# A change to a kernel

A Trainium2 kernel in raw Bass. Each change is traced through the code before it is run; then its result is given, and at the end why.

## The inputs

From the reference program:

~~~python
kernel_name = 'mk_xattn_ffn_d1_seqx_r8_f685d3'
~~~

The reference program's inputs, by name, type and shape:

~~~text
x: float32 [4, 256, 256]
ctx_512: float32 [4, 256, 64]
L0_xattn_Wq: float32 [64, 64]
L0_xattn_Wk: float32 [64, 64]
L0_xattn_gamma_raw: float32 []
L0_ffn_gate_w: float32 [8, 256]
L0_ffn_w1: float32 [8, 128, 256]
L0_ffn_w2: float32 [8, 256, 128]
L0_ffn_w3: float32 [8, 128, 256]
L0_ffn_ws1: float32 [128, 256]
L0_ffn_ws2: float32 [256, 128]
L0_ffn_ws3: float32 [128, 256]
~~~

## The kernel

This version passes the check below. Parts that the changes do not touch are left out, as marked.

~~~python
import concourse.bass as bass
from concourse import mybir
from contextlib import ExitStack
F32 = mybir.dt.float32
F32R = mybir.dt.float32r
I32 = mybir.dt.int32
ALU = mybir.AluOpType
ACT = mybir.ActivationFunctionType
AXIS = mybir.AxisListType
P = 128
B = 4
LAST = B - 1
N = 256
D = 256
DC = 64
HEADS = 4
T = N // P
KD = D // P
E = 8
INTER = 128
TOPK = int(N * 0.3)
SIM_SCALE = 1.0 / (float(DC // HEADS) ** 0.5 * HEADS)
LOWEST = -3.0e38
ROUNDS = (TOPK + 7) // 8
WINDOW = 16
AIM = TOPK - WINDOW // 2 - 1
FIRST_PIVOT = 0.6
DENSITY = 118.0
SECOND_STEP = 0.8
STEP = 0.5 / DENSITY
STEP2 = STEP * SECOND_STEP
BIAS = float(N - 2 * AIM)
FILL = 6
SLOTS = 1 + E // 2
HIT_COL = 128
def experts_of(slot):
    return [0] if slot == 0 else [2 * slot - 1, 2 * slot]
def attention_ffn(nc, x, ctxT, wqkT, gamma, gateT, w1t, w3t, w2t, ws1t, ws3t, ws2t, out):
    es = ExitStack()
    with es:
        def sb(name, shape, dt=F32):
            return es.enter_context(nc.sbuf_tensor(name, shape, dt))
        def pb(name):
            return es.enter_context(nc.psum_tensor(name, [P, 512], F32))
        def sem(name):
            return es.enter_context(nc.semaphore(name))
        gates = [nc.dram_tensor(f"gates_{b}", (2, P, T, E // 2), F32).ap() for b in range(B)]
# ... lines 48 to 62 left out
        plus_half = sb("plus_half", [P, T])
        above = sb("above", [P, T, WINDOW])
# ... lines 65 to 72 left out
        mv0 = [sb(f"mv0_{b}", [P, T, 2]) for b in range(B)]
        dev = [sb(f"dev_{b}", [P, T]) for b in range(B)]
        step = [sb(f"step_{b}", [P, T]) for b in range(B)]
# ... lines 76 to 78 left out
        neg_base = [sb(f"neg_base_{b}", [P, T]) for b in range(B)]
        pivot_base = [sb(f"pivot_base_{b}", [P, T]) for b in range(B)]
        pivot_part = [sb(f"pivot_part_{b}", [P, T]) for b in range(B)]
        var0 = [sb(f"var0_{b}", [P, T]) for b in range(B)]
        mean1 = sb("mean1", [P, T])
        neg_pivot = [[sb(f"neg_pivot_{b}_{i}", [P, T]) for i in range(2)] for b in range(B)]
        sides = [[sb(f"sides_{i}_{t}", [P, N]) for t in range(T)] for i in range(2)]
        balance = [[sb(f"balance_{b}_{i}", [P, T]) for i in range(2)] for b in range(B)]
        pivot = [sb(f"pivot_{b}", [P, T]) for b in range(B)]
        first_delta = sb("first_delta", [P, T])
        count = sb("count", [P, T])
        not_over = sb("not_over", [P, T])
        not_under = sb("not_under", [P, T])
        score_sum = sb("score_sum", [P, T])
        score_sq = sb("score_sq", [P, T])
        mean_sq = sb("mean_sq", [P, T])
        squares = [sb(f"squares{t}", [P, N]) for t in range(T)]
        over = sb("over", [P, T, N])
        near = sb("near", [P, T, WINDOW])
        hit = sb("hit", [P, T])
        hits = sb("hits", [1, 1], I32)
        kth_pick = sb("kth_pick", [P, T, WINDOW])
        kth = sb("kth", [P, T])
        sig = [sb(f"sig_{b}", [P, T, N]) for b in range(B)]
        masked = sb("masked", [P, T, N])
# ... lines 104 to 151 left out
        ps_first = [ps_c, ps_y]
# ... lines 153 to 161 left out
        dve_self = sem("dve_self")
# ... lines 163 to 166 left out
        above_ready = sem("above_ready")
# ... lines 168 to 179 left out
        first_sim = sem("first_sim")
        first_stats = sem("first_stats")
        sim_ready = sem("sim_ready")
        sim_copied = sem("sim_copied")
        tanh_ready = sem("tanh_ready")
        sig_ready = sem("sig_ready")
        sums_ready = sem("sums_ready")
        stats0_ready = sem("stats0_ready")
        dev0_ready = sem("dev0_ready")
        pivot0_ready = sem("pivot0_ready")
        balance0_ready = sem("balance0_ready")
        pivot1_ready = sem("pivot1_ready")
        part_ready = sem("part_ready")
        balance1_ready = sem("balance1_ready")
        pivot_ready = sem("pivot_ready")
        count_ready = sem("count_ready")
        kth_ready = sem("kth_ready")
        hit_ready = sem("hit_ready")
        hits_ready = sem("hits_ready")
        hits_taken = sem("hits_taken")
        fallback = [sem(f"fallback{b}") for b in range(B)]
# ... lines 201 to 203 left out
        masked_ready = sem("masked_ready")
# ... lines 205 to 234 left out
        def index(b, s):
            return SLOTS * b + s
        def gated(b, s):
            return 4 * b + s
        def width(s):
            return N * len(experts_of(s))
# ... lines 241 to 266 left out
            def store(b):
                sp.wait_ge(fin_ready, T * (b + 1))
                sp.dma_start(out[b].rearrange("(t p) d -> p t d", p=P), fin[b % 2][:, :, :]).then_inc(out_done, 16)
            def store_tile(b, t):
                sp.wait_ge(fin_ready, T * b + t + 1)
                sp.dma_start(out[b, t * P:(t + 1) * P, :], fin[b % 2][:, t, :]).then_inc(out_done, 16)
# ... lines 273 to 280 left out
        def _(pool):
            done = [0]
            def link(ins):
                done[0] += 1
                ins.then_inc(pool_self, 1)
                pool.wait_ge(pool_self, done[0])
            def lower_up(s, a):
                e = slice(experts_of(s)[0], experts_of(s)[-1] + 1)
                pool.wait_ge(up_hi_ready, 2 * s + a + 1)
                nc.gpsimd.tensor_tensor(up_lo[:, e, a], up_raw[:, e, a], up_hi[:, e, a].bitcast(F32),
                                        ALU.subtract).then_inc(up_lo_ready, 1)
            def lower_down(s):
                ps = experts_of(s)
                a, z_ = ps[0], ps[-1] + 1
                pool.wait_ge(dn_hi_ready, s + 1)
                nc.gpsimd.tensor_tensor(dn_lo[:, a:z_], dn_raw[:, a:z_], dn_hi[:, a:z_].bitcast(F32),
                                        ALU.subtract).then_inc(dn_lo_ready, 1)
            def lower_gate():
                pool.wait_ge(gate_hi, 1)
                nc.gpsimd.tensor_tensor(gate_r[:, :, 1, :], gate_sb[:, :, :], gate_r[:, :, 0, :].bitcast(F32),
                                        ALU.subtract).then_inc(gate_ready, 1)
            def norm1(b):
                pool.wait_ge(stats1_ready, b + 1)
                link(nc.gpsimd.tensor_scalar(var1[:, :], mv1[b][:, :, 1], 1e-5, None, ALU.add))
                link(nc.gpsimd.tensor_tensor(rs1[:, :], var1[:, :], minus_half[:, :], ALU.pow))
                if b == 0:
                    pool.wait_ge(gamma_ready, 1)
                link(nc.gpsimd.tensor_scalar(c1[:, :], rs1[:, :], g_rest[:, 0:1], None, ALU.mult))
                nc.gpsimd.tensor_scalar(sc1[b][:, :], c1[:, :], 1.0, None, ALU.add)
                link(nc.gpsimd.tensor_tensor(mc1[:, :], mv1[b][:, :, 0], c1[:, :], ALU.mult))
                nc.gpsimd.tensor_scalar(bi1[b][:, :], mc1[:, :], -1.0, None, ALU.mult).then_inc(scale1_ready, 1)
            def deviation0():
                pool.wait_ge(stats0_ready, 1)
                link(nc.gpsimd.tensor_tensor(dev[0][:, :], mv0[0][:, :, 1], plus_half[:, :], ALU.pow))
                nc.gpsimd.tensor_scalar(step[0][:, :], dev[0][:, :], 1.0 / DENSITY, None, ALU.mult).then_inc(dev0_ready, 1)
            def steps(b):
                if b == 1:
                    pool.wait_ge(sums_ready, 1)
                    link(nc.gpsimd.tensor_scalar(mean1[:, :], score_sum[:, :], 1.0 / N, None, ALU.mult))
                    link(nc.gpsimd.tensor_tensor(mean_sq[:, :], mean1[:, :], mean1[:, :], ALU.mult))
                    link(nc.gpsimd.tensor_tensor(var0[b][:, :], score_sq[:, :], mean_sq[:, :], ALU.subtract))
                    var, mean = var0[b][:, :], mean1[:, :]
                else:
                    pool.wait_ge(stats0_ready, b)
                    var, mean = mv0[b][:, :, 1], mv0[b][:, :, 0]
                link(nc.gpsimd.tensor_tensor(dev[b][:, :], var, plus_half[:, :], ALU.pow))
                for i, k in enumerate((-FIRST_PIVOT, -FIRST_PIVOT - STEP * BIAS, FIRST_PIVOT + (STEP + STEP2) * BIAS)):
                    nc.gpsimd.tensor_scalar(offset[b][i][:, :], dev[b][:, :], k, None, ALU.mult).then_inc(pool_self, 1)
                    done[0] += 1
                for k, dst in ((STEP, step[b]), (-STEP, neg_step[b]), (STEP2, step2[b])):
                    nc.gpsimd.tensor_scalar(dst[:, :], dev[b][:, :], k, None, ALU.mult)
                pool.wait_ge(pool_self, done[0])
                for i, (dst, op) in enumerate(((neg_pivot[b][0], ALU.subtract), (neg_base[b], ALU.subtract),
                                               (pivot_base[b], ALU.add))):
                    last = nc.gpsimd.tensor_tensor(dst[:, :], offset[b][i][:, :], mean, op)
                last.then_inc(pivot0_ready, 1)
            def find_hits(b):
                pool.wait_ge(count_ready, b + 1)
                nc.gpsimd.tensor_scalar(not_over[:, :], count[:, :], float(TOPK - 1), None, ALU.is_le)
                link(nc.gpsimd.tensor_scalar(not_under[:, :], count[:, :], float(TOPK - WINDOW), None, ALU.is_ge))
                if b >= 1:
                    pool.wait_ge(hits_ready, b)
                nc.gpsimd.tensor_tensor(hit[:, :], not_over[:, :], not_under[:, :], ALU.mult).then_inc(hit_ready, 1)
            def add_masked(b):
                pool.wait_ge(norm1_done, b + 1)
                pool.wait_ge(masked_ready, T * (b + 1))
                nc.gpsimd.tensor_tensor(base[:, :, :], ln1[:, :, :], masked[:, :, :],
                                        ALU.add).then_inc(base_ready, 1)
            def norm2(b):
                pool.wait_ge(stats2_ready, b + 1)
                link(nc.gpsimd.tensor_scalar(var2[:, :], mv2[:, :, 1], 1e-5, None, ALU.add))
                if b == 0:
                    nc.gpsimd.tensor_tensor(rs2[:, :], var2[:, :], minus_half[:, :], ALU.pow).then_inc(rs2_ready, 1)
                else:
                    link(nc.gpsimd.tensor_tensor(rs2[:, :], var2[:, :], minus_half[:, :], ALU.pow))
                    link(nc.gpsimd.tensor_tensor(mrs2[:, :], mv2[:, :, 0], rs2[:, :], ALU.mult))
                    nc.gpsimd.tensor_scalar(nb2[:, :], mrs2[:, :], -1.0, None, ALU.mult).then_inc(rs2_ready, 1)
            def gate(b, s):
                i, k = index(b, s), gated(b, s) - 1
                pool.wait_ge(prod_ready, i + 1)
                pool.wait_ge(weights_in[(s - 1) // 2], 16 * (b + 1))
                if k >= 2:
                    pool.wait_ge(glo_ready, k - 1)
                w = weights[(s - 1) // 2][:, :].rearrange("p (q t e) -> p e t q", q=P, t=T)
                e = 2 * ((s - 1) % 2)
                nc.gpsimd.tensor_tensor(gc[k % 2][:, :].rearrange("p (n t q) -> p n t q", n=2, t=T),
                                        prod[s][:, :].rearrange("p (n t q) -> p n t q", n=2, t=T),
                                        w[:, e:e + 2], ALU.mult).then_inc(gc_ready, 1)
            def make_ones():
                nc.gpsimd.memset(ones[:, :], 1.0).then_inc(ones_ready, 1)
            def make_halves():
                nc.gpsimd.memset(plus_half[:, :], 0.5).then_inc(pool_self, 1)
                nc.gpsimd.memset(minus_half[:, :], -0.5).then_inc(pool_self, 1)
                done[0] += 2
                pool.wait_ge(pool_self, done[0])
            def make_ident():
                nc.gpsimd.memset(ident[:, :], 0.0).then_inc(ident_ready, 1)
                pool.wait_ge(ident_ready, 1)
                nc.gpsimd.affine_select(out=ident[:, :], in_=ident[:, :], compare_op=ALU.not_equal, fill=1.0, base=0,
                                        pattern=[[-1, P]], channel_multiplier=1).then_inc(ident_ready, 1)
            def make_ranks():
                nc.gpsimd.iota(above[:, :, :], pattern=[[0, T], [-1, WINDOW]], base=TOPK - 1, channel_multiplier=0,
                               allow_small_or_imprecise_dtypes=True).then_inc(above_ready, 1)
            def make_routing_consts():
                nc.gpsimd.memset(lgx[:, :, :], LOWEST)
                nc.gpsimd.memset(take[:, :, :], LOWEST).then_inc(consts_ready, 1)
            make_ones()
            make_halves()
            make_ident()
            make_ranks()
            make_routing_consts()
            lower_gate()
            deviation0()
            norm1(0)
            find_hits(0)
            lower_up(0, 0)
            lower_up(0, 1)
            steps(1)
            lower_up(1, 0)
            lower_up(1, 1)
            lower_up(2, 0)
            lower_up(2, 1)
            norm2(0)
# ... lines 404 to 443 left out
        def _(act):
# ... lines 445 to 448 left out
            def upper_up(s, a):
                e = slice(experts_of(s)[0], experts_of(s)[-1] + 1)
                act.wait_ge(w_in[s], 48)
                nc.scalar.activation(up_hi[:, e, a], up_raw[:, e, a], ACT.Copy).then_inc(up_hi_ready, 1)
            def upper_down(s):
                ps = experts_of(s)
                a, z_ = ps[0], ps[-1] + 1
                act.wait_ge(w_in[s], 48)
                nc.scalar.activation(dn_hi[:, a:z_], dn_raw[:, a:z_], ACT.Copy).then_inc(dn_hi_ready, 1)
            def copy_q0():
                act.wait_ge(qk_ready, 1)
                nc.scalar.activation(qkT[0][0:DC, 0, :], ps_qk[0][0:DC, 0:N], ACT.Copy).then_inc(qk_copied, 1)
            def tanh_first():
                for t in range(T):
                    act.wait_ge(first_stats, t + 1)
                    last = nc.scalar.activation(sig[0][:, t, :], ps_first[t][:, 0:N], ACT.Tanh, scale=SIM_SCALE / 2)
                last.then_inc(tanh_ready, 1)
            def copy_qk(b):
                act.wait_ge(qk_ready, b + 1)
                for a in range(2):
                    nc.scalar.activation(qkT[b][0:DC, a, :], ps_qk[b][a * DC:(a + 1) * DC, 0:N], ACT.Copy)\
                        .then_inc(qk_copied, 1)
            def copy_scores(b):
                v = ps_sim[b][:, :].rearrange("p (t n) -> p t n", t=T)
                act.wait_ge(sim_ready, b)
                for t in range(T):
                    nc.scalar.activation(scores[b][:, t, :], v[:, t, :], ACT.Copy).then_inc(sim_copied, 1)
                nc.scalar.activation(sig[b][:, :, :], v, ACT.Tanh, scale=SIM_SCALE / 2).then_inc(tanh_ready, 1)
# ... lines 477 to 487 left out
            def sigmoid(b):
                act.wait_ge(tanh_ready, b + 1)
                if b == 0:
                    act.wait_ge(gamma_ready, 1)
                nc.scalar.activation(sig[b][:, :, :], sig[b][:, :, :], ACT.Identity, bias=g_quarter[:, 0:1],
                                     scale=g_quarter[:, 0:1]).then_inc(sig_ready, 1)
            def normed1(b):
                act.wait_ge(scale1_ready, b + 1)
# ... lines 496 to 504 left out
            def first_balance(b):
                act.wait_ge(pivot0_ready, b)
                if b >= 2:
                    act.wait_ge(balance0_ready, T * (b - 1))
                for t in range(T):
                    nc.scalar.activation(sides[0][t][:, :], scores[b][:, t, :], ACT.Sign,
                                         bias=neg_pivot[b][0][:, t:t + 1],
                                         accum_out=balance[b][0][:, t:t + 1]).then_inc(balance0_ready, 1)
            def second_balance(b):
                if b >= 2:
# ... lines 515 to 523 left out
                for t in range(T):
                    act.wait_ge(pivot1_ready, T * (b - 1) + t + 1)
                    nc.scalar.activation(sides[1][t][:, :], scores[b][:, t, :], ACT.Sign,
                                         bias=neg_pivot[b][1][:, t:t + 1],
                                         accum_out=balance[b][1][:, t:t + 1]).then_inc(balance1_ready, 1)
            def last_pivot(b):
                for t in range(T):
                    act.wait_ge(balance1_ready, T * (b - 1) + t + 1)
                    act.wait_ge(part_ready, T * (b - 1) + t + 1)
                    last = nc.scalar.activation(pivot[b][:, t:t + 1], balance[b][1][:, t:t + 1], ACT.Identity,
                                                bias=pivot_part[b][:, t:t + 1], scale=step2[b][:, t:t + 1])
                last.then_inc(pivot_ready, 1)
            def normed2(b):
                act.wait_ge(rs2_ready, b + 1)
                for t in range(T):
                    nc.scalar.activation(z[:, t, :], x1[b % 3][:, t, :], ACT.Identity, bias=nb2[:, t:t + 1],
                                         scale=rs2[:, t:t + 1]).then_inc(z_ready, 1)
            def high_z(b):
                act.wait_ge(zT_ready, b + 1)
                if b >= 2:
                    act.wait_ge(u_ready, index(b - 1, 0))
                    act.wait_ge(logits_ready, b - 1)
                nc.scalar.activation(z_hi[b % 2][:, :, :], ps_b[:, :].rearrange("p (k n) -> p k n", k=KD),
                                     ACT.Copy).then_inc(zhi_ready, 1)
            def silu(b, s):
                i, w = index(b, s), width(s)
                act.wait_ge(h_ready, i + 1)
                if i >= 2:
                    act.wait_ge(prod_ready, i - 1)
                nc.scalar.activation(sil[i % 2][:, :w], ps_h[i % 2][:, :w], ACT.Silu).then_inc(silu_ready, 1)
            def high_g(b, s):
# ... lines 555 to 561 left out
                src = gs if s == 0 else gc[(gated(b, s) - 1) % 2]
                nc.scalar.activation(g_hi[s][:, :], src[:, :], ACT.Copy).then_inc(ghi0_ready if s == 0 else ghi_ready, 1)
            def tanh_logits(b):
                act.wait_ge(lgd_ready, b + 1)
                if b >= 1:
                    act.wait_ge(exp_ready, b)
                nc.scalar.activation(th[:, :, :], lgd[:, :, :], ACT.Tanh, scale=0.5).then_inc(th_ready, 1)
            def tanh_gamma():
                act.wait_ge(gamma_in, 16)
                nc.scalar.activation(g_tanh[:, :], gamma_sb[:, :], ACT.Tanh, scale=0.5).then_inc(gamma_tanh, 1)
            def upper_gate():
                act.wait_ge(gate_in, 16)
                nc.scalar.activation(gate_r[:, :, 0, :], gate_sb[:, :, :], ACT.Copy).then_inc(gate_hi, 1)
            copy_q0()
            tanh_first()
            tanh_gamma()
            copy_qk(1)
            upper_gate()
            copy_qk(2)
            copy_qk(3)
            upper_up(0, 0)
            upper_up(0, 1)
            copy_scores_summed()
            upper_up(1, 0)
            upper_up(1, 1)
            sigmoid(0)
            normed1(0)
# ... lines 589 to 668 left out
        def _(dve):
            done = [0]
            near_mark = [0] * T
            def link(ins):
                done[0] += 1
                ins.then_inc(dve_self, 1)
                dve.wait_ge(dve_self, done[0])
            def stats(src, st, mv, ready):
                for t in range(T):
                    last = nc.vector.bn_stats(st[:, t, :], src[:, t, :])
                link(last)
                for t in range(T):
                    last = nc.vector.bn_aggr(mv[:, t, :], st[:, t, :])
                last.then_inc(ready, 1)
            def zero_rows():
                nc.vector.memset(wqk_sb[DC:P, :, :], 0.0)
                nc.vector.memset(ctx_sb[DC:P, 0:N], 0.0)
                nc.vector.memset(qkT[0][DC:P, :, :], 0.0).then_inc(rows_ready, 1)
                nc.vector.memset(ctx_sb[DC:P, N:], 0.0)
                for b in range(1, B):
                    last = nc.vector.memset(qkT[b][DC:P, :, :], 0.0)
                last.then_inc(rows_ready, 1)
            def norm1(b):
                dve.wait_ge(x_in[b], 16)
                stats(x_sb[:, b], st1[b], mv1[b], stats1_ready)
            def copy_k0():
                dve.wait_ge(qk_ready, 1)
                nc.vector.tensor_copy(qkT[0][0:DC, 1, :], ps_qk[0][DC:2 * DC, 0:N]).then_inc(k0_copied, 1)
            def first_score_stats():
                for t in range(T):
                    dve.wait_ge(first_sim, t + 1)
                    nc.vector.bn_stats(st0[0][:, t, :], ps_first[t][:, 0:N]).then_inc(first_stats, 1)
                dve.wait_ge(first_stats, T)
                for t in range(T):
                    last = nc.vector.bn_aggr(mv0[0][:, t, :], st0[0][:, t, :])
                last.then_inc(stats0_ready, 1)
            def score_stats(b):
                for t in range(T):
                    dve.wait_ge(sim_copied, T * (b - 1) + t + 1)
                    last = nc.vector.bn_stats(st0[b][:, t, :], scores[b][:, t, :])
                link(last)
                for t in range(T):
                    last = nc.vector.bn_aggr(mv0[b][:, t, :], st0[b][:, t, :])
                last.then_inc(stats0_ready, 1)
            def scores_of(b, t):
                return ps_first[t][:, 0:N] if b == 0 else scores[b][:, t, :]
            def over_of(b):
                bank = {0: None, 1: ps_y}.get(b, ps_b)
                return over[:, :, :] if b == 0 else bank[:, :].rearrange("p (t n) -> p t n", t=T)
            def count_over(b):
                for t in range(T):
                    last = nc.vector.tensor_scalar(over_of(b)[:, t, :], scores_of(b, t), pivot[b][:, t:t + 1], 0.0,
                                                   ALU.is_gt, ALU.add, accum_out=count[:, t:t + 1])
                return last
            def pivots0():
                dve.wait_ge(dev0_ready, 1)
                link(nc.vector.scalar_tensor_tensor(pivot[0][:, :], dev[0][:, :], FIRST_PIVOT, mv0[0][:, :, 0],
                                                    ALU.mult, ALU.add))
                dve.wait_ge(tanh_ready, 1)
                for aim_step in (1.0, SECOND_STEP):
                    link(count_over(0))
                    link(nc.vector.tensor_scalar(first_delta[:, :], count[:, :], float(AIM), aim_step,
                                                 ALU.subtract, ALU.mult))
                    link(nc.vector.tensor_tensor(first_delta[:, :], first_delta[:, :], step[0][:, :], ALU.mult))
                    link(nc.vector.tensor_tensor(pivot[0][:, :], pivot[0][:, :], first_delta[:, :], ALU.add))
            def count_above(b):
                if b >= 1:
                    dve.wait_ge(pivot_ready, b)
                    dve.wait_ge(hit_ready, b)
                if b == 1:
                    dve.wait_ge(masked_ready, T)
                if b >= 2:
                    dve.wait_ge(zlo_ready, b)
                count_over(b).then_inc(count_ready, 1)
            def drop_above(b):
                dve.wait_ge(count_ready, b + 1)
                for t in range(T):
                    nc.vector.scalar_tensor_tensor(left[:, t, :], over_of(b)[:, t, :], LOWEST, scores_of(b, t),
                                                   ALU.mult, ALU.add).then_inc(dve_self, 1)
                    done[0] += 1
                    near_mark[t] = done[0]
            def take_near(b, r):
                for t in range(T):
                    if r > 0:
                        dve.wait_ge(dve_self, near_mark[t])
                        nc.vector.match_replace(out=left[:, t, :], in_to_replace=near[:, t, 8 * r - 8:8 * r],
                                                in_values=left[:, t, :], imm_value=LOWEST).then_inc(dve_self, 1)
                        done[0] += 1
                        near_mark[t] = done[0]
                for t in range(T):
                    dve.wait_ge(dve_self, near_mark[t])
                    nc.vector.max(near[:, t, 8 * r:8 * r + 8], left[:, t, :]).then_inc(dve_self, 1)
                    done[0] += 1
                    near_mark[t] = done[0]
            def pick_kth(b):
                if b == 0:
                    dve.wait_ge(above_ready, 1)
                for t in range(T):
                    dve.wait_ge(dve_self, near_mark[t])
                    last = nc.vector.scalar_tensor_tensor(kth_pick[:, t, :], above[:, t, :], count[:, t:t + 1],
                                                          near[:, t, :], ALU.is_equal, ALU.mult,
                                                          accum_out=kth[:, t:t + 1])
                last.then_inc(kth_ready, 1)
                dve.wait_ge(kth_ready, b + 1)
            def read_hits(b):
                dve.wait_ge(hits_ready, b + 1)
                nc.vector.tensor_copy(hits[:, :], ps_a[0:1, HIT_COL:HIT_COL + 1]).then_inc(hits_taken, 1)
            def check_hits(b):
                dve.wait_ge(hits_taken, b + 1)
                all_hits = dve.value_load(hits[0:1, 0:1], min_val=0, max_val=N)
                with dve.If(all_hits < N):
                    n = 0
                    for t in range(T):
                        dve.wait_ge(dve_self, near_mark[t])
                        nc.vector.tensor_copy(left[:, t, :], scores_of(b, t)).then_inc(fallback[b], 1)
                        n += 1
                    for r in range(ROUNDS - 1):
                        for t in range(T):
                            dve.wait_ge(fallback[b], n - 1)
                            nc.vector.max(top8[:, t, :], left[:, t, :]).then_inc(fallback[b], 1)
                            n += 1
                        for t in range(T):
                            dve.wait_ge(fallback[b], n - 1)
                            nc.vector.match_replace(out=left[:, t, :], in_to_replace=top8[:, t, :],
                                                    in_values=left[:, t, :], imm_value=LOWEST)\
                                .then_inc(fallback[b], 1)
                            n += 1
                    nc.vector.memset(count[:, :], float(8 * (ROUNDS - 1))).then_inc(fallback[b], 1)
                    n += 1
                    dve.wait_ge(fallback[b], n)
                    for t in range(T):
                        nc.vector.max(near[:, t, 0:8], left[:, t, :]).then_inc(fallback[b], 1)
                        n += 1
                    dve.wait_ge(fallback[b], n)
            def mask(b):
                dve.wait_ge(sig_ready, b + 1)
                for t in range(T):
                    nc.vector.scalar_tensor_tensor(masked[:, t, :], scores_of(b, t), kth[:, t:t + 1],
                                                   sig[b][:, t, :], ALU.is_ge, ALU.mult).then_inc(masked_ready, 1)
            def add_masked0():
                dve.wait_ge(norm1_done, 1)
                dve.wait_ge(masked_ready, T)
                nc.vector.tensor_tensor(base[:, :, :], masked[:, :, :],
                                        ps_ln[:, :].rearrange("p (t n) -> p t n", t=T), ALU.add).then_inc(base_ready, 1)
            def residual1(b):
                dve.wait_ge(maskT_ready, b + 1)
                dve.wait_ge(base_ready, b + 1)
                nc.vector.tensor_tensor(x1[b % 3][:, :, :], base[:, :, :],
                                        ps_a[:, :].rearrange("p (t n) -> p t n", t=T), ALU.add).then_inc(x1_ready, 1)
                dve.wait_ge(x1_ready, b + 1)
                stats(x1[b % 3], st2, mv2, stats2_ready)
            def norm2_first():
                dve.wait_ge(rs2_ready, 1)
                dve.wait_ge(stats2_ready, 1)
                for t in range(T):
                    nc.vector.tensor_scalar(z[:, t, :], x1[0][:, t, :], mv2[:, t, 0:1], rs2[:, t:t + 1],
                                            ALU.subtract, ALU.mult).then_inc(z_ready, 1)
            def low_z(b):
                dve.wait_ge(zhi_ready, b + 1)
                nc.vector.tensor_tensor(z_lo[b % 2][:, :, :], ps_b[:, :].rearrange("p (k n) -> p k n", k=KD),
                                        z_hi[b % 2][:, :, :].bitcast(F32), ALU.subtract).then_inc(zlo_ready, 1)
            def route_a(b):
                if b == 0:
                    dve.wait_ge(consts_ready, 1)
                dve.wait_ge(logits_ready, b + 1)
                nc.vector.tensor_reduce(lgx[:, :, 0:E],
                                        ps_c[:, 0:T * 2 * E].rearrange("p (t a e) -> p t e a", t=T, a=2),
                                        axis=AXIS.X, op=ALU.add).then_inc(lgx_ready, 1)
                dve.wait_ge(lgx_ready, b + 1)
                for t in range(T):
# ... lines 839 to 842 left out
                nc.vector.tensor_tensor(lgd[:, :, :], lgx[:, :, 0:E], lg8[:, :, 0:1].broadcast_to([P, T, E]),
                                        ALU.subtract).then_inc(lgd_ready, 1)
                link(nc.vector.tensor_copy(take[:, :, 0:2], lg8[:, :, 0:2]))
                for t in range(T):
# ... lines 847 to 850 left out
            def route_b(b):
                dve.wait_ge(th_ready, b + 1)
                link(nc.vector.tensor_scalar(th_below[:, :, :], th[:, :, :], -1.0, 1.0, ALU.mult, ALU.add))
                link(nc.vector.reciprocal(th_below[:, :, :], th_below[:, :, :]))
                nc.vector.scalar_tensor_tensor(ex[:, :, :], th[:, :, :], 1.0, th_below[:, :, :],
                                               ALU.add, ALU.mult).then_inc(exp_ready, 1)
                dve.wait_ge(exp_ready, b + 1)
                nc.vector.tensor_reduce(exs[:, :], ex[:, :, :], axis=AXIS.X, op=ALU.add).then_inc(dve_self, 1)
                done[0] += 1
                nc.vector.tensor_tensor(exc[:, :, :], ex[:, :, :], chosen[:, :, :], ALU.mult)
                dve.wait_ge(dve_self, done[0])
                link(nc.vector.reciprocal(exr[:, :], exs[:, :]))
                if b >= 1:
                    dve.wait_ge(gates_out, 16 * b)
                nc.vector.tensor_tensor(comb[:, :, :, :].rearrange("p i t e -> p t i e"),
                                        exc[:, :, :].rearrange("p t (i e) -> p t i e", i=2),
                                        exr[:, :].unsqueeze(2).unsqueeze(3).broadcast_to([P, T, 2, E // 2]),
                                        ALU.mult).then_inc(comb_ready, 1)
            def gate_values(b, s):
                i, w = index(b, s), width(s)
                dve.wait_ge(silu_ready, i + 1)
                dve.wait_ge(u_ready, i + 1)
                if s == 0 and b >= 1:
                    dve.wait_ge(ghi0_ready, b)
                    dve.wait_ge(glo0_ready, b)
                elif b >= 1:
                    dve.wait_ge(gc_ready, gated(b - 1, s))
                dst = gs if s == 0 else prod[s]
                nc.vector.tensor_tensor(dst[:, :w], sil[i % 2][:, :w], ps_u[i % 2][:, :w],
                                        ALU.mult).then_inc(prod_ready, 1)
            def low_g(b, s):
                i = index(b, s)
                if s == 0:
                    dve.wait_ge(ghi0_ready, b + 1)
                else:
                    dve.wait_ge(ghi_ready, gated(b, s))
                if b >= 1:
                    dve.wait_ge(down_done, i - SLOTS + 1)
                src = gs if s == 0 else gc[(gated(b, s) - 1) % 2]
                nc.vector.tensor_tensor(g_lo[s][:, :], src[:, :], g_hi[s][:, :].bitcast(F32),
                                        ALU.subtract).then_inc(glo0_ready if s == 0 else glo_ready, 1)
            def residual2(b):
                dve.wait_ge(down_done, index(b + 1, 0))
                if b >= 2:
                    dve.wait_ge(out_done, 16 * (b - 1))
                nc.vector.tensor_tensor(fin[b % 2][:, :, :], x1[b % 3][:, :, :],
                                        ps_y[:, :].rearrange("p (t d) -> p t d", t=T), ALU.add).then_inc(fin_ready, T)
            def residual2_tile(b, t):
                dve.wait_ge(last_tile, t + 1)
                if t == 0:
                    dve.wait_ge(out_done, 16 * (b - 1))
                src = ps_a if t == 1 else ps_y
                nc.vector.tensor_tensor(fin[b % 2][:, t, :], x1[b % 3][:, t, :], src[:, t * D:(t + 1) * D],
                                        ALU.add).then_inc(fin_ready, 1)
            def gamma_parts():
                dve.wait_ge(gamma_tanh, 1)
                nc.vector.tensor_scalar(g_rest[:, :], g_tanh[:, :], -0.5, 0.5, ALU.mult, ALU.add)
                nc.vector.tensor_scalar(g_quarter[:, :], g_tanh[:, :], 0.125, 0.125, ALU.mult, ALU.add)\
                    .then_inc(gamma_ready, 1)
            zero_rows()
            copy_k0()
            first_score_stats()
            norm1(0)
            gamma_parts()
            pivots0()
            count_above(0)
            drop_above(0)
            take_near(0, 0)
            take_near(0, 1)
            read_hits(0)
            check_hits(0)
            pick_kth(0)
            mask(0)
            add_masked0()
            residual1(0)
            count_above(1)
            norm2_first()
            drop_above(1)
            low_z(0)
            take_near(1, 0)
            norm1(1)
            route_a(0)
            gate_values(0, 0)
            take_near(1, 1)
            score_stats(2)
            read_hits(1)
            check_hits(1)
            pick_kth(1)
            mask(1)
            gate_values(0, 1)
            route_b(0)
            low_g(0, 0)
            norm1(2)
            residual1(1)
            gate_values(0, 2)
            score_stats(3)
            norm1(3)
            gate_values(0, 3)
# ... lines 949 to 951 left out
            for b in range(1, LAST):
                low_g(b - 1, 2)
                gate_values(b, 0)
                route_a(b)
                count_above(b + 1)
                low_g(b - 1, 3)
                drop_above(b + 1)
                take_near(b + 1, 0)
                gate_values(b, 1)
                take_near(b + 1, 1)
                read_hits(b + 1)
                route_b(b)
                check_hits(b + 1)
                pick_kth(b + 1)
                mask(b + 1)
                low_g(b - 1, 4)
                gate_values(b, 2)
                low_g(b, 0)
                residual1(b + 1)
                gate_values(b, 3)
                low_z(b + 1)
                residual2(b - 1)
                low_g(b, 1)
                gate_values(b, 4)
# ... lines 976 to 994 left out
        def _(pe):
            def keep_warm(n):
                pe.wait_ge(ones_ready, 1)
                for _ in range(n):
                    nc.tensor.matmul(ps_u[1][:, 0:P], ones[:, :], ones[:, :], start=True, stop=True)
# ... lines 1000 to 1008 left out
            def similar0():
                pe.wait_ge(qk_copied, 1)
                pe.wait_ge(k0_copied, 1)
                for t in range(T):
                    nc.tensor.matmul(ps_first[t][:, 0:N], qkT[0][:, 0, t * P:(t + 1) * P], qkT[0][:, 1, :],
                                     start=True, stop=True).then_inc(first_sim, 1)
# ... lines 1015 to 1022 left out
            def sum_hits(b):
# ... lines 1024 to 1028 left out
                for t in range(T):
                    last = nc.tensor.matmul(ps_a[:, HIT_COL:HIT_COL + 1], ones[:, :], hit[:, t:t + 1],
                                            start=(t == 0), stop=(t == T - 1))
                last.then_inc(hits_ready, 1)
            def transpose_masked(b):
                if b == 0:
                    pe.wait_ge(ident_ready, 2)
                pe.wait_ge(hits_taken, b + 1)
                for t in range(T):
                    pe.wait_ge(masked_ready, T * b + t + 1)
                    for j in range(T):
                        last = nc.tensor.transpose(ps_a[:, j * N + t * P:j * N + (t + 1) * P],
                                                   masked[:, t, j * P:(j + 1) * P], ident[:, :])
                last.then_inc(maskT_ready, 1)
            def transpose_z(b):
                if b == 0:
                    pe.wait_ge(tanh_ready, 2)
                else:
                    pe.wait_ge(zlo_ready, b)
                for t in range(T):
# ... lines 1049 to 1053 left out
            def logits(b):
                if b == 0:
                    pe.wait_ge(gate_ready, 1)
                    pe.wait_ge(masked_ready, T)
                else:
                    pe.wait_ge(lgx_ready, b)
# ... lines 1060 to 1071 left out
            def up(b, s):
# ... lines 1073 to 1075 left out
                if i == 0:
                    pe.wait_ge(base_ready, 1)
                    pe.wait_ge(tanh_ready, 3)
                if i == 1:
                    pe.wait_ge(tanh_ready, 4)
                if i >= 2:
                    pe.wait_ge(silu_ready, i - 1)
# ... lines 1083 to 1124 left out
            def down(b, s):
                down_wait(b, s)
                for n, e in enumerate(experts_of(s)):
                    for t in range(T):
                        last = down_tile(b, s, n, e, t)
                last.then_inc(down_done, 1)
            def down_last():
                down_wait(LAST, SLOTS - 1)
                for t in range(T):
                    for n, e in enumerate(experts_of(SLOTS - 1)):
                        last = down_tile(LAST, SLOTS - 1, n, e, t)
                    last.then_inc(last_tile, 1)
# ... lines 1137 to 1188 left out
def kernel(**inputs):
# ... lines 1190 to 1193 left out
    def up_layout(w):
        e = w.shape[0]
        return w.transpose(2, 0, 1).reshape(KD, P, e, INTER).transpose(1, 2, 0, 3)
# ... lines 1197 to 1211 left out
    args = [nc.dram_tensor(k, v.shape, mybir.dt.from_np(v.dtype), kind="ExternalInput").ap()
            for k, v in arrays.items()]
    args.append(nc.dram_tensor("out_x", (B, N, D), F32, kind="ExternalOutput").ap())
# ... lines 1215 to 1218 left out
~~~

## The check

Each version is built for the chip and then run in the instruction-level simulator with its race detector on. The run must end, and the outputs must be finite and agree with the reference within bounds. A version can fail by a data race, a semaphore race, a deadlock, NaN or inf, wrong values, a read of memory that it has not written, or a refusal by the build. The simulator fills memory that was never written with NaN and refuses most reads of bytes that still belong to an earlier tile. The race detector takes semaphore waits and drains, with what follows from them, as order. Queue order serves between TensorE's matmuls and transposes, except in the row-tile case below; on another engine it does not order a compute instruction's write after an earlier compute instruction's read, whatever the distance. It also counts as data races, when nothing orders them, two engines on one PSUM bank and 32-partition quadrant, reads included; two matmuls from different row tiles of one tiling mode into one bank and quadrant; and two Pool instructions in which different Q7 cores both read or both write the same 16 partitions, the cores being counted from each operand's start partition. A wait on an engine's compute instruction covers its earlier compute instructions. Most reads of SBUF or PSUM bytes last written under another tensor's name are refused, padding included.

## Change 1, to the kernel above

~~~diff
--- before.py
+++ after.py
@@ -85,7 +85,22 @@
         sides = [[sb(f"sides_{i}_{t}", [P, N]) for t in range(T)] for i in range(2)]
         balance = [[sb(f"balance_{b}_{i}", [P, T]) for i in range(2)] for b in range(B)]
         pivot = [sb(f"pivot_{b}", [P, T]) for b in range(B)]
-        first_delta = sb("first_delta", [P, T])
+        aim0 = sb("aim0", [P, T])
+        aim1 = sb("aim1", [P, T])
+        part0 = sb("part0", [P, T])
+        scale_a = sb("scale_a", [P, T])
+        scale_b = sb("scale_b", [P, T])
+        shift_a = sb("shift_a", [P, T])
+        shift_b = sb("shift_b", [P, T])
+        step_a = sb("step_a", [P, T])
+        step_b = sb("step_b", [P, T])
+        shifted_a = sb("shifted_a", [P, T])
+        shifted_b = sb("shifted_b", [P, T])
+        from_a = sb("from_a", [P, T])
+        from_b = sb("from_b", [P, T])
+        lean = sb("lean", [P, 2])
+        lean_sides = [sb(f"lean_sides{i}", [P, N]) for i in range(2)]
+        looked = sb("looked", [P, 1])
         count = sb("count", [P, T])
         not_over = sb("not_over", [P, T])
         not_under = sb("not_under", [P, T])
@@ -186,6 +201,13 @@
         sums_ready = sem("sums_ready")
         stats0_ready = sem("stats0_ready")
         dev0_ready = sem("dev0_ready")
+        aim_ready = sem("aim_ready")
+        span_ready = sem("span_ready")
+        lean_ready = sem("lean_ready")
+        lean_aim_ready = sem("lean_aim_ready")
+        lean_part_ready = sem("lean_part_ready")
+        lean_pivot_ready = sem("lean_pivot_ready")
+        checked = sem("checked")
         pivot0_ready = sem("pivot0_ready")
         balance0_ready = sem("balance0_ready")
         pivot1_ready = sem("pivot1_ready")
@@ -311,8 +333,15 @@
                 nc.gpsimd.tensor_scalar(bi1[b][:, :], mc1[:, :], -1.0, None, ALU.mult).then_inc(scale1_ready, 1)
             def deviation0():
                 pool.wait_ge(stats0_ready, 1)
-                link(nc.gpsimd.tensor_tensor(dev[0][:, :], mv0[0][:, :, 1], plus_half[:, :], ALU.pow))
-                nc.gpsimd.tensor_scalar(step[0][:, :], dev[0][:, :], 1.0 / DENSITY, None, ALU.mult).then_inc(dev0_ready, 1)
+                nc.gpsimd.tensor_tensor(dev[0][:, :], mv0[0][:, :, 1], plus_half[:, :], ALU.pow).then_inc(dev0_ready, 1)
+            def spans0():
+                pool.wait_ge(dev0_ready, 1)
+                nc.gpsimd.tensor_tensor(step_a[:, :], dev[0][:, :], scale_a[:, :], ALU.mult)
+                nc.gpsimd.tensor_tensor(step_b[:, :], dev[0][:, :], scale_b[:, :], ALU.mult)
+                nc.gpsimd.tensor_tensor(shifted_a[:, :], dev[0][:, :], shift_a[:, :], ALU.mult)
+                link(nc.gpsimd.tensor_tensor(shifted_b[:, :], dev[0][:, :], shift_b[:, :], ALU.mult))
+                nc.gpsimd.tensor_tensor(from_a[:, :], shifted_a[:, :], mv0[0][:, :, 0], ALU.add)
+                nc.gpsimd.tensor_tensor(from_b[:, :], shifted_b[:, :], mv0[0][:, :, 0], ALU.add).then_inc(span_ready, 1)
             def steps(b):
                 if b == 1:
                     pool.wait_ge(sums_ready, 1)
@@ -344,6 +373,7 @@
             def add_masked(b):
                 pool.wait_ge(norm1_done, b + 1)
                 pool.wait_ge(masked_ready, T * (b + 1))
+                pool.wait_ge(checked, b + 1)
                 nc.gpsimd.tensor_tensor(base[:, :, :], ln1[:, :, :], masked[:, :, :],
                                         ALU.add).then_inc(base_ready, 1)
             def norm2(b):
@@ -373,6 +403,14 @@
                 nc.gpsimd.memset(minus_half[:, :], -0.5).then_inc(pool_self, 1)
                 done[0] += 2
                 pool.wait_ge(pool_self, done[0])
+            def make_spans():
+                for dst, counted, balanced in ((scale_a, 2 * STEP, -STEP), (scale_b, 2 * STEP2, -STEP2),
+                                               (shift_a, FIRST_PIVOT - 2 * STEP * AIM, FIRST_PIVOT + STEP * BIAS),
+                                               (shift_b, FIRST_PIVOT - 2 * (STEP + STEP2) * AIM,
+                                                FIRST_PIVOT + (STEP + STEP2) * BIAS)):
+                    nc.gpsimd.memset(dst[:, 0:1], counted)
+                    last = nc.gpsimd.memset(dst[:, 1:2], balanced)
+                link(last)
             def make_ident():
                 nc.gpsimd.memset(ident[:, :], 0.0).then_inc(ident_ready, 1)
                 pool.wait_ge(ident_ready, 1)
@@ -389,8 +427,10 @@
             make_ident()
             make_ranks()
             make_routing_consts()
+            make_spans()
+            deviation0()
+            spans0()
             lower_gate()
-            deviation0()
             norm1(0)
             find_hits(0)
             lower_up(0, 0)
@@ -533,6 +573,25 @@
                     last = nc.scalar.activation(pivot[b][:, t:t + 1], balance[b][1][:, t:t + 1], ACT.Identity,
                                                 bias=pivot_part[b][:, t:t + 1], scale=step2[b][:, t:t + 1])
                 last.then_inc(pivot_ready, 1)
+            def lean_first():
+                act.wait_ge(aim_ready, 1)
+                nc.scalar.activation(lean_sides[0][:, :], ps_first[1][:, 0:N], ACT.Sign, bias=aim0[:, 1:2], scale=-1.0,
+                                     accum_out=lean[:, 0:1]).then_inc(lean_ready, 1)
+            def lean_second():
+                act.wait_ge(lean_ready, 1)
+                act.wait_ge(span_ready, 1)
+                nc.scalar.activation(aim1[:, 1:2], lean[:, 0:1], ACT.Identity, bias=from_a[:, 1:2],
+                                     scale=step_a[:, 1:2]).then_inc(lean_aim_ready, 1)
+                nc.scalar.activation(part0[:, 1:2], lean[:, 0:1], ACT.Identity, bias=from_b[:, 1:2],
+                                     scale=step_a[:, 1:2]).then_inc(lean_part_ready, 1)
+                act.wait_ge(lean_aim_ready, 1)
+                nc.scalar.activation(lean_sides[1][:, :], ps_first[1][:, 0:N], ACT.Sign, bias=aim1[:, 1:2], scale=-1.0,
+                                     accum_out=lean[:, 1:2]).then_inc(lean_ready, 1)
+            def lean_last():
+                act.wait_ge(lean_ready, 2)
+                act.wait_ge(lean_part_ready, 1)
+                nc.scalar.activation(pivot[0][:, 1:2], lean[:, 1:2], ACT.Identity, bias=part0[:, 1:2],
+                                     scale=step_b[:, 1:2]).then_inc(lean_pivot_ready, 1)
             def normed2(b):
                 act.wait_ge(rs2_ready, b + 1)
                 for t in range(T):
@@ -575,7 +634,10 @@
             copy_q0()
             tanh_first()
             tanh_gamma()
+            lean_first()
             copy_qk(1)
+            lean_second()
+            lean_last()
             upper_gate()
             copy_qk(2)
             copy_qk(3)
@@ -720,17 +782,33 @@
                     last = nc.vector.tensor_scalar(over_of(b)[:, t, :], scores_of(b, t), pivot[b][:, t:t + 1], 0.0,
                                                    ALU.is_gt, ALU.add, accum_out=count[:, t:t + 1])
                 return last
-            def pivots0():
+            def aims0():
                 dve.wait_ge(dev0_ready, 1)
-                link(nc.vector.scalar_tensor_tensor(pivot[0][:, :], dev[0][:, :], FIRST_PIVOT, mv0[0][:, :, 0],
-                                                    ALU.mult, ALU.add))
-                dve.wait_ge(tanh_ready, 1)
-                for aim_step in (1.0, SECOND_STEP):
-                    link(count_over(0))
-                    link(nc.vector.tensor_scalar(first_delta[:, :], count[:, :], float(AIM), aim_step,
-                                                 ALU.subtract, ALU.mult))
-                    link(nc.vector.tensor_tensor(first_delta[:, :], first_delta[:, :], step[0][:, :], ALU.mult))
-                    link(nc.vector.tensor_tensor(pivot[0][:, :], pivot[0][:, :], first_delta[:, :], ALU.add))
+                nc.vector.scalar_tensor_tensor(aim0[:, :], dev[0][:, :], FIRST_PIVOT, mv0[0][:, :, 0],
+                                               ALU.mult, ALU.add).then_inc(aim_ready, 1)
+            def count_first(t, at):
+                return nc.vector.tensor_scalar(over[:, t, :], scores_of(0, t), at[:, t:t + 1], 0.0,
+                                               ALU.is_gt, ALU.add, accum_out=count[:, t:t + 1])
+            def narrow0(i):
+                if i == 0:
+                    dve.wait_ge(aim_ready, 1)
+                    dve.wait_ge(tanh_ready, 1)
+                    link(count_first(0, aim0))
+                    dve.wait_ge(span_ready, 1)
+                    nc.vector.tensor_scalar(part0[:, 0:1], count[:, 0:1], step_a[:, 0:1], from_b[:, 0:1],
+                                            ALU.mult, ALU.add)
+                    link(nc.vector.tensor_scalar(aim1[:, 0:1], count[:, 0:1], step_a[:, 0:1], from_a[:, 0:1],
+                                                 ALU.mult, ALU.add))
+                else:
+                    link(count_first(0, aim1))
+                    link(nc.vector.tensor_scalar(pivot[0][:, 0:1], count[:, 0:1], step_b[:, 0:1], part0[:, 0:1],
+                                                 ALU.mult, ALU.add))
+            def count_last0(t):
+                if t == 1:
+                    dve.wait_ge(lean_pivot_ready, 1)
+                last = count_first(t, pivot[0])
+                if t == 1:
+                    last.then_inc(count_ready, 1)
             def count_above(b):
                 if b >= 1:
                     dve.wait_ge(pivot_ready, b)
@@ -760,26 +838,33 @@
                     nc.vector.max(near[:, t, 8 * r:8 * r + 8], left[:, t, :]).then_inc(dve_self, 1)
                     done[0] += 1
                     near_mark[t] = done[0]
-            def pick_kth(b):
-                if b == 0:
-                    dve.wait_ge(above_ready, 1)
-                for t in range(T):
-                    dve.wait_ge(dve_self, near_mark[t])
-                    last = nc.vector.scalar_tensor_tensor(kth_pick[:, t, :], above[:, t, :], count[:, t:t + 1],
-                                                          near[:, t, :], ALU.is_equal, ALU.mult,
-                                                          accum_out=kth[:, t:t + 1])
-                last.then_inc(kth_ready, 1)
-                dve.wait_ge(kth_ready, b + 1)
+            def pick_kth(t):
+                return nc.vector.scalar_tensor_tensor(kth_pick[:, t, :], above[:, t, :], count[:, t:t + 1],
+                                                      near[:, t, :], ALU.is_equal, ALU.mult,
+                                                      accum_out=kth[:, t:t + 1])
+            def mask(b, t):
+                return nc.vector.scalar_tensor_tensor(masked[:, t, :], scores_of(b, t), kth[:, t:t + 1],
+                                                      sig[b][:, t, :], ALU.is_ge, ALU.mult)
             def read_hits(b):
                 dve.wait_ge(hits_ready, b + 1)
                 nc.vector.tensor_copy(hits[:, :], ps_a[0:1, HIT_COL:HIT_COL + 1]).then_inc(hits_taken, 1)
-            def check_hits(b):
+            def select(b):
+                if b == 0:
+                    dve.wait_ge(above_ready, 1)
+                for t in range(T):
+                    dve.wait_ge(dve_self, near_mark[t])
+                    last = pick_kth(t)
+                last.then_inc(kth_ready, 1)
                 dve.wait_ge(hits_taken, b + 1)
                 all_hits = dve.value_load(hits[0:1, 0:1], min_val=0, max_val=N)
+                dve.wait_ge(kth_ready, b + 1)
+                dve.wait_ge(sig_ready, b + 1)
+                for t in range(T):
+                    mask(b, t).then_inc(masked_ready, 1)
                 with dve.If(all_hits < N):
                     n = 0
+                    dve.wait_ge(masked_ready, T * (b + 1))
                     for t in range(T):
-                        dve.wait_ge(dve_self, near_mark[t])
                         nc.vector.tensor_copy(left[:, t, :], scores_of(b, t)).then_inc(fallback[b], 1)
                         n += 1
                     for r in range(ROUNDS - 1):
@@ -800,11 +885,15 @@
                         nc.vector.max(near[:, t, 0:8], left[:, t, :]).then_inc(fallback[b], 1)
                         n += 1
                     dve.wait_ge(fallback[b], n)
-            def mask(b):
-                dve.wait_ge(sig_ready, b + 1)
-                for t in range(T):
-                    nc.vector.scalar_tensor_tensor(masked[:, t, :], scores_of(b, t), kth[:, t:t + 1],
-                                                   sig[b][:, t, :], ALU.is_ge, ALU.mult).then_inc(masked_ready, 1)
+                    for t in range(T):
+                        pick_kth(t).then_inc(fallback[b], 1)
+                        n += 1
+                    dve.wait_ge(fallback[b], n)
+                    for t in range(T):
+                        mask(b, t).then_inc(fallback[b], 1)
+                        n += 1
+                    dve.wait_ge(fallback[b], n)
+                nc.vector.memset(looked[:, :], 0.0).then_inc(checked, 1)
             def add_masked0():
                 dve.wait_ge(norm1_done, 1)
                 dve.wait_ge(masked_ready, T)
@@ -912,15 +1001,16 @@
             first_score_stats()
             norm1(0)
             gamma_parts()
-            pivots0()
-            count_above(0)
+            aims0()
+            narrow0(0)
+            narrow0(1)
+            count_last0(0)
+            count_last0(1)
             drop_above(0)
             take_near(0, 0)
             take_near(0, 1)
             read_hits(0)
-            check_hits(0)
-            pick_kth(0)
-            mask(0)
+            select(0)
             add_masked0()
             residual1(0)
             count_above(1)
@@ -934,9 +1024,7 @@
             take_near(1, 1)
             score_stats(2)
             read_hits(1)
-            check_hits(1)
-            pick_kth(1)
-            mask(1)
+            select(1)
             gate_values(0, 1)
             route_b(0)
             low_g(0, 0)
@@ -961,9 +1049,7 @@
                 take_near(b + 1, 1)
                 read_hits(b + 1)
                 route_b(b)
-                check_hits(b + 1)
-                pick_kth(b + 1)
-                mask(b + 1)
+                select(b + 1)
                 low_g(b - 1, 4)
                 gate_values(b, 2)
                 low_g(b, 0)
@@ -1036,6 +1122,7 @@
                 pe.wait_ge(hits_taken, b + 1)
                 for t in range(T):
                     pe.wait_ge(masked_ready, T * b + t + 1)
+                    pe.wait_ge(checked, b + 1)
                     for j in range(T):
                         last = nc.tensor.transpose(ps_a[:, j * N + t * P:j * N + (t + 1) * P],
                                                    masked[:, t, j * P:(j + 1) * P], ident[:, :])
~~~

### Trace

1. The diff in order.
- Buffers: `first_delta` goes. `aim0`, `aim1`, `part0`, `scale_*`, `shift_*`, `step_*`, `shifted_*`, `from_*`, `lean`, `lean_sides` and `looked` come, about 2.2 KiB per partition.
- Semaphores: seven new ones.
- Pool: `deviation0` becomes one instruction on `dev0_ready`. `spans0` and `make_spans` are new, and `deviation0` and `spans0` move ahead of `lower_gate`. `add_masked` waits `checked`.
- ACT: `lean_first`, `lean_second` and `lean_last` read `ps_first[1]` and write column 1 of `aim1`, `part0` and `pivot[0]`.
- DVE: `pivots0` and `count_above(0)` become `aims0`, `narrow0`, `count_first` and `count_last0`. `check_hits`, `pick_kth` and `mask` merge into `select`, with the fallback after the masks.
- PE: `transpose_masked` waits `checked`.

2. Arithmetic of column 0. The old update was pivot += (count - AIM) * dev/DENSITY, and 1/DENSITY = 2*STEP. The new `aim1` = count*2*STEP*dev + dev*(FIRST_PIVOT - 2*STEP*AIM) + mean, which is the same. `part0` takes `from_b`, whose shift subtracts 2*(STEP+STEP2)*AIM. The second count adds 2*STEP2*dev*count, so the old result is reproduced.

3. Arithmetic of column 1. With `scale=-1.0` and bias the aim, Sign gives +1 below and -1 above, so lean = N - 2*count. Then 2*STEP*(count - AIM) = STEP*(BIAS - lean). The code has `balanced` = -STEP and FIRST_PIVOT + STEP*BIAS. The second round uses -STEP2 and (STEP+STEP2)*BIAS. Signs agree. Ties only shift the pivot slightly, because the final count is taken exactly with `is_gt` at `pivot[0]`.

4. Pool setup. Each pass of `make_spans` writes both columns and links its second memset, so four waits cover eight memsets. `deviation0` waits `stats0_ready` 1, and `plus_half` was waited in `make_halves`. `spans0` waits `dev0_ready` 1. The link on `shifted_b` covers `step_a`, `step_b` and `shifted_a`. `from_b` carries `span_ready`, which covers all earlier Pool writes. Every operand starts at partition 0, so each Q7 core stays on its own 16 partitions. Operands are SBUF only.

5. Can the moved waits form a cycle? ACT runs `tanh_gamma`, then `lean_first` waiting `aim_ready`. DVE reaches `aims0` after `gamma_parts`, which needs `gamma_tanh`, already issued by ACT. `aims0` needs `dev0_ready`, which needs `stats0_ready` from DVE's earlier `first_score_stats`. `lean_second` needs `span_ready`. Pool supplies it before `lower_gate`, which needs `gate_hi` from ACT's later `upper_gate`. Had `spans0` stayed behind `lower_gate` this would lock; the moved calls prevent it. `copy_qk(1)` waits `qk_ready` 2; its producer `project` is left out, but that wait stands behind no new PE wait, since `checked` is waited only in `transpose_masked`.

6. ACT chain. `lean[:, 0:1]` is written with `lean_ready` 1 and waited. `aim1[:, 1:2]` is waited through `lean_aim_ready`, `part0[:, 1:2]` through `lean_part_ready`, and the second lean through `lean_ready` 2. The second increment comes after the wait for the first, so no threshold is ambiguous. The Identity activations' bias and scale are [P,1] fp32 pointers, as in `last_pivot`.

7. DVE chain. `link(count_first(0, aim0))`, then `span_ready`, then `part0` and a linked `aim1`. That link covers both reads of `count[:, 0:1]` before the next count overwrites it. `link(count_first(0, aim1))` is followed by a linked pivot. `count_last0(0)` reads column 0 of the pivot after that link. `count_last0(1)` waits `lean_pivot_ready`. ACT and DVE write separate bytes of `aim1`, `part0` and `pivot[0]`. `count_ready` on the second instruction covers the first, so `find_hits(0)` and `drop_above(0)` see both.

8. Do ACT and DVE meet in one PSUM bank? ACT's lean passes read `ps_first[1]` = `ps_y` while DVE reads `ps_first[0]` = `ps_c`. ACT last reads `ps_c` in `tanh_first`, and DVE waits `tanh_ready` 1. DVE's bn_stats of `ps_y` finished before `aims0`, since `first_stats` T is waited. DVE returns to `ps_y` only after `lean_pivot_ready`, which follows `lean_ready` 2. These are separate [P,512] fp32 tensors, one bank each.

9. `select(0)`, no fallback. Each `near_mark` wait precedes its own pick, and `kth_ready` 1 and `sig_ready` 1 precede the masks. `hits_taken` 1 precedes `value_load`. Masks raise `masked_ready` to 2, then the memset raises `checked` to 1. For b=1 `masked_ready` reaches 4 and `checked` 2; for b=3 they reach 8 and 4. The earlier readers of `masked` are ordered by `maskT_ready` and `base_ready` in `residual1(b-1)`, which stands before `select(b)` in the printed sequences for b=1 and b=2; the loop's `residual1(b + 1)` does so for b=3.

10. Fallback branch. It waits `masked_ready` T*(b+1), which covers reads of `kth` and `sig` and the first masked writes. `left` was last read by `max`, covered by the `near_mark` waits. `memset(count)` follows `pick_kth` under `kth_ready` and Pool's reads through `hit_ready`, `hits_ready` and `hits_taken`. Count becomes 8*9 = 72 and TOPK is 76; `above` holds 75-j, so j=3 picks the fourth of the next eight, the 76th. A full `fallback` wait follows each new stage, so `checked` rises after the rewritten masks.

11. Who may act on `masked_ready` before the fallback rewrites? `add_masked` and `transpose_masked` also wait `checked`. `add_masked0` is on DVE behind the fallback waits. `count_above(1)` is later on DVE too. `logits(0)` waits `masked_ready` T, not `checked`, and writes `ps_c`, which the fallback of batch 0 reads. Its operand `z_hi` needs `zhi_ready`, then `zT_ready`, `z_ready`, `rs2_ready`, `stats2_ready`, and `residual1(0)`'s `maskT_ready`, hence `checked` 1. Part of `logits` is left out, but it must read z, so that data chain orders it. `up(0, 0)` waits `base_ready` 1, after the branch.

12. Is `looked` or `hits` rewritten unsafely? `looked` has no reader. Two of its memsets are separated by `maskT_ready`, reached through `checked`. `hits` is loaded by `value_load` before the next `read_hits`, as DVE's sequence places them. `step[0]` is unused now and no printed line reads it. Unwritten memory: both columns of every new operand have a writer before the first read.

13. Weighing. The riskiest access is batch 0's late fallback read of `ps_c` beside `logits(0)`; `pe.wait_ge(checked, b + 1)` in `transpose_masked` closes it through the z chain. The other delicate place, the ACT/DVE column split, is closed by `lean_pivot_ready`. No fault shows, so the forecast is a pass, with the left-out PE lines as the remaining doubt.

Verdict before the run: it passes the check (chance of passing: 85 in 100).

### Result

The version passed the check.

## Why change 1 passed

A near version deadlocked:

~~~text
DeadlockException: Deadlock detected!
simulate(): machine quiescent with 40 timeline(s) still parked — deadlock:
  core 0 I-131: parked on SemWait { wait: SyncWait { sync_type: semaphore, id: 123, ant_name: Some("gate_hi"), wait_mode: sem_ge_imm, wait_value: Some(1), wait_reg: None }, receive_overhead_ns: 35 }
  core 0 I-1631: parked on SemWait { wait: SyncWait { sync_type: semaphore, id: 130, ant_name: Some("qk_copied"), wait_mode: sem_ge_imm, wait_value: Some(3), wait_reg: None }, receive_overhead_ns: 29 }
[cut]
~~~

From that version to this one:

~~~diff
--- before.py
+++ after.py
@@ -429,7 +429,7 @@
             make_routing_consts()
             make_spans()
-            lower_gate()
             deviation0()
             spans0()
+            lower_gate()
             norm1(0)
             find_hits(0)
~~~

The risky place is the new coupling of ACT to Pool. `lean_first` waits `aim_ready`, which `aims0` raises after `dev0_ready` from Pool's `deviation0`. `lean_second` waits `span_ready` from Pool's `spans0`. Both stand ahead of `upper_gate()` on ACT, and `upper_gate` alone raises `gate_hi`, on which Pool's `lower_gate` waits. The order `deviation0()`, `spans0()`, `lower_gate()` keeps this acyclic: Pool signals before it waits on ACT.

The near version differs only in `lower_gate()` standing first. Its message shows a wait for `gate_hi` 1, which is the wait in `lower_gate`. The rest follows from the code: DVE stays at `dev0_ready`, ACT at `aim_ready`, and `upper_gate` is never reached. The second printed wait, `qk_copied` 3, fits: `copy_q0` gives 1 and `copy_qk(1)`, held behind `lean_first`, gives 2 more. Its waiter is likely on PE; that line is left out.

Before the change `lower_gate()` also preceded `deviation0()`, harmlessly, because nothing ACT issued up to `upper_gate` waited on Pool's deviation.

The rule comes from the code: each engine issues in order, so a signal placed behind a wait that needs it never comes.

On a chip. No chip run of this version is shown, and a pass in the simulator leaves that open.

The trace in hindsight. The forecast was right. Step 5 decided it: it names `lower_gate` ahead of `spans0` as a lock and the moved calls as what prevents it. In the near version `deviation0` is behind too, so the code stops ACT earlier, at `aim_ready`. Step 4 is false on `make_spans`: `link(last)` stands after the loop, so one wait, not four, covers the eight memsets; the order still holds, because a wait on an engine's compute instruction covers its earlier compute instructions. Step 1's "about 2.2 KiB" recounts to 2164 bytes, about 2.1 KiB. Step 10's 72, 76 and j=3 hold. Step 5 rested partly on the left-out `project`, and step 11 on the left-out part of `logits`. The pass settles the doubt about the unseen PE waits for this run. Whether the run entered the fallback branch is not shown, so its reordering rests on steps 10 and 11.

To carry over. When a change makes one engine wait on a signal from another ahead of its existing instructions, check that the other engine raises that signal before any wait that those later instructions must satisfy.
